# Attention steps: queries made one tile ahead, and the postponed-row jobs split into finer stages, with buffer counts rebalanced

A Trainium2 kernel in Tile, reviewed for correctness before it was run.

## The reference

~~~python
import numpy as np
import jax
import jax.numpy as jnp
def _softmax(x, axis=-1):
    return jax.nn.softmax(x, axis=axis)
def _gelu(x):
    return jax.nn.gelu(x, approximate=True)
def _silu(x):
    return jax.nn.silu(x)
def _sigmoid(x):
    return jax.nn.sigmoid(x)
def _layernorm(x, axis=-1, eps=1e-5):
    m = jnp.mean(x, axis=axis, keepdims=True)
    v = jnp.var(x, axis=axis, keepdims=True)
    return (x - m) / jnp.sqrt(v + eps)
def _scatter_add(tgt, idx, src, axis=0):
    return tgt.at[idx].add(src)
def _segment_sum(src, seg, n):
    return jax.ops.segment_sum(src, seg, n)
kernel_name = 'mk_adj_resnorm_d4_adj_256_1f9602'
def setup_inputs(seed: int = 0):
    np.random.seed(seed)
    _w = jnp.asarray
    def _rec_inputs():
        import jax
        import jax.numpy as jnp
        _gk = jax.random.key(seed)
        x = -0.0002928 + 1 * jax.random.normal(jax.random.fold_in(_gk, 1), (4096, 256), jnp.float32)
        _a = jax.random.bernoulli(jax.random.fold_in(_gk, 2), 0.00390625, (4096, 4096))
        _a = jnp.logical_or(_a, jnp.swapaxes(_a, -1, -2))
        _a = jnp.logical_or(_a, jnp.eye(4096, dtype=bool))
        _af = _a.astype(jnp.float32)
        adj = _af
        return x, adj
    x, adj = _rec_inputs()
    def _L0_gnn_setup():
        import jax, jax.numpy as jnp
        import numpy as np
        N = 16384
        D_IN = 256
        D_OUT = 256
        EDGE_P = 0.002
        key = jax.random.key(seed)
        k1, k2, k3 = jax.random.split(key, 3)
        x = jax.random.normal(k1, (N, D_IN), dtype=jnp.float32)
        adj = (jax.random.uniform(k2, (N, N), dtype=jnp.float32) < EDGE_P).astype(jnp.float32)
        W = jax.random.normal(k3, (2 * D_IN, D_OUT), dtype=jnp.float32) * (1.0 / np.sqrt(2 * D_IN))
        b = jnp.zeros((D_OUT,), dtype=jnp.float32)
        return {'x': x, 'adj': adj, 'W': W, 'b': b}
    _L0_gnn_all = _L0_gnn_setup()
    _L0_gnn_in = {k: v for k, v in _L0_gnn_all.items() if k in ('W', 'b', )}
    del _L0_gnn_all
    def _L1_gnn_setup():
        import jax, jax.numpy as jnp
        import numpy as np
        D_IN = 256
        D_ATTN = 64
        STEPS = 2
        TOP_P = 0.9
        TAU = 1.0
        LN_EPS = 1e-05
        N_NODES = 8192
        def _top_p_attention(X, W1, W2, W3):
            q = X @ W1.T @ W2.T
            k = X @ W3.T
            logits = q @ k.T / TAU
            probs = jax.nn.softmax(logits, axis=-1)
            idx = jnp.argsort(-probs, axis=-1)
            sp = jnp.take_along_axis(probs, idx, axis=-1)
            cs = jnp.cumsum(sp, axis=-1)
            keep_sorted = cs - sp < TOP_P
            rows = jnp.arange(probs.shape[0])[:, None]
            mask = jnp.zeros(probs.shape, dtype=bool).at[rows, idx].set(keep_sorted)
            A = probs * mask
            return A / jnp.maximum(A.sum(-1, keepdims=True), 1e-12)
        key = jax.random.key(seed)
        ks = jax.random.split(key, 8)
        N, d, da, steps = (N_NODES, D_IN, D_ATTN, STEPS)
        X = jax.random.normal(ks[0], (N, d), dtype=jnp.float32)
        S = jax.random.uniform(ks[1], (N, N), dtype=jnp.float32)
        W1 = jax.random.normal(ks[2], (da, d), dtype=jnp.float32) / np.sqrt(d)
        W2 = jax.random.normal(ks[3], (da, da), dtype=jnp.float32) / np.sqrt(da)
        W3 = jax.random.normal(ks[4], (da, d), dtype=jnp.float32) / np.sqrt(d)
        U1 = jax.random.normal(ks[5], (steps, d, d), dtype=jnp.float32) / np.sqrt(d)
        U2 = jax.random.normal(ks[6], (steps, d, d), dtype=jnp.float32) / np.sqrt(d)
        ln_g = jnp.ones((d,), dtype=jnp.float32)
        ln_b = jnp.zeros((d,), dtype=jnp.float32)
        return {'X': X, 'S': S, 'W1': W1, 'W2': W2, 'W3': W3, 'U1': U1, 'U2': U2, 'ln_g': ln_g, 'ln_b': ln_b}
    _L1_gnn_all = _L1_gnn_setup()
    _L1_gnn_in = {k: v for k, v in _L1_gnn_all.items() if k in ('W1', 'W2', 'W3', 'U1', 'U2', 'ln_g', 'ln_b', )}
    del _L1_gnn_all
    def _L2_gnn_setup():
        import jax, jax.numpy as jnp
        import numpy as np
        N = 8192
        D = 256
        OUT = 256
        AVG_DEG = 32
        key = jax.random.key(seed)
        k1, k2, k3, k4, k5 = jax.random.split(key, 5)
        node_features = jax.random.normal(k1, (N, D), dtype=jnp.float32)
        edge_features = jax.random.normal(k2, (N, N), dtype=jnp.float32)
        u = jax.random.uniform(k3, (N, N), dtype=jnp.float32)
        adj = jnp.where(u < AVG_DEG / N, 1.0, 0.0).astype(jnp.float32)
        stdv = 1.0 / np.sqrt(OUT)
        weight = jax.random.uniform(k4, (2 * D + 1, OUT), minval=-stdv, maxval=stdv, dtype=jnp.float32)
        bias = jax.random.uniform(k5, (OUT,), minval=-stdv, maxval=stdv, dtype=jnp.float32)
        return {'node_features': node_features, 'edge_features': edge_features, 'adj': adj, 'weight': weight, 'bias': bias}
    _L2_gnn_all = _L2_gnn_setup()
    _L2_gnn_in = {k: v for k, v in _L2_gnn_all.items() if k in ('weight', 'bias', )}
    del _L2_gnn_all
    def _L3_gnn_setup():
        import jax, jax.numpy as jnp
        import numpy as np
        N = 8192
        IN_DIM = 256
        OUT_DIM = 256
        key = jax.random.key(seed)
        k1, k2, k3, k4 = jax.random.split(key, 4)
        x = jax.random.normal(k1, (N, IN_DIM), dtype=jnp.float32)
        adj = jax.random.uniform(k2, (N, N), dtype=jnp.float32)
        bound = 1.0 / np.sqrt(IN_DIM)
        W = jax.random.uniform(k3, (IN_DIM, OUT_DIM), dtype=jnp.float32, minval=-bound, maxval=bound)
        b = jax.random.uniform(k4, (OUT_DIM,), dtype=jnp.float32, minval=-bound, maxval=bound)
        return {'x': x, 'adj': adj, 'W': W, 'b': b}
    _L3_gnn_all = _L3_gnn_setup()
    _L3_gnn_in = {k: v for k, v in _L3_gnn_all.items() if k in ('W', 'b', )}
    del _L3_gnn_all
    return {
        "x": x,
        "adj": adj,
        "L0_gnn_W": _L0_gnn_in["W"],
        "L0_gnn_b": _L0_gnn_in["b"],
        "L1_gnn_W1": _L1_gnn_in["W1"],
        "L1_gnn_W2": _L1_gnn_in["W2"],
        "L1_gnn_W3": _L1_gnn_in["W3"],
        "L1_gnn_U1": _L1_gnn_in["U1"],
        "L1_gnn_U2": _L1_gnn_in["U2"],
        "L1_gnn_ln_g": _L1_gnn_in["ln_g"],
        "L1_gnn_ln_b": _L1_gnn_in["ln_b"],
        "L2_gnn_weight": _L2_gnn_in["weight"],
        "L2_gnn_bias": _L2_gnn_in["bias"],
        "L3_gnn_W": _L3_gnn_in["W"],
        "L3_gnn_b": _L3_gnn_in["b"],
    }
def reference(x, adj, L0_gnn_W, L0_gnn_b, L1_gnn_W1, L1_gnn_W2, L1_gnn_W3, L1_gnn_U1, L1_gnn_U2, L1_gnn_ln_g, L1_gnn_ln_b, L2_gnn_weight, L2_gnn_bias, L3_gnn_W, L3_gnn_b):
    import jax
    import jax.numpy as jnp
    def _L0_gnn_ref(x, adj, W, b):
        import jax, jax.numpy as jnp
        import numpy as np
        N = 16384
        D_IN = 256
        D_OUT = 256
        EDGE_P = 0.002
        deg = jnp.sum(adj, axis=1, keepdims=True)
        agg = adj @ x / jnp.maximum(deg, 1.0)
        h = jnp.concatenate([x, agg], axis=-1)
        return jax.nn.relu(h @ W + b)
    def _L1_gnn_ref(X, S, W1, W2, W3, U1, U2, ln_g, ln_b):
        import jax, jax.numpy as jnp
        import numpy as np
        D_IN = 256
        D_ATTN = 64
        STEPS = 2
        TOP_P = 0.9
        TAU = 1.0
        LN_EPS = 1e-05
        N_NODES = 8192
        def _top_p_attention(X, W1, W2, W3):
            q = X @ W1.T @ W2.T
            k = X @ W3.T
            logits = q @ k.T / TAU
            probs = jax.nn.softmax(logits, axis=-1)
            idx = jnp.argsort(-probs, axis=-1)
            sp = jnp.take_along_axis(probs, idx, axis=-1)
            cs = jnp.cumsum(sp, axis=-1)
            keep_sorted = cs - sp < TOP_P
            rows = jnp.arange(probs.shape[0])[:, None]
            mask = jnp.zeros(probs.shape, dtype=bool).at[rows, idx].set(keep_sorted)
            A = probs * mask
            return A / jnp.maximum(A.sum(-1, keepdims=True), 1e-12)
        N = X.shape[0]
        R = S + jnp.eye(N, dtype=X.dtype)
        R = R / R.sum(-1, keepdims=True)
        Z = jnp.zeros_like(X)
        Xf = X
        Xa = X
        for n in range(STEPS):
            A = _top_p_attention(Xa, W1, W2, W3)
            Xf = R @ Xf
            Xa = A @ Xa
            Z = Z + Xf @ U1[n].T + Xa @ U2[n].T
        h = X + Z
        mu = h.mean(-1, keepdims=True)
        var = jnp.mean((h - mu) ** 2, axis=-1, keepdims=True)
        return (h - mu) / jnp.sqrt(var + LN_EPS) * ln_g + ln_b
    def _L2_gnn_ref(node_features, edge_features, adj, weight, bias):
        import jax, jax.numpy as jnp
        import numpy as np
        N = 8192
        D = 256
        OUT = 256
        AVG_DEG = 32
        neighbor_node_features = adj @ node_features
        neighbor_edge_features = jnp.einsum('ij,ji->i', adj, edge_features)[:, None]
        support = jnp.concatenate((node_features, neighbor_node_features, neighbor_edge_features), axis=1)
        return support @ weight + bias
    def _L3_gnn_ref(x, adj, W, b):
        import jax, jax.numpy as jnp
        import numpy as np
        N = 8192
        IN_DIM = 256
        OUT_DIM = 256
        n = adj.shape[0]
        A_hat = adj + jnp.eye(n, dtype=adj.dtype)
        degree = A_hat.sum(axis=1)
        d_inv_sqrt = degree ** (-0.5)
        A_norm = A_hat * d_inv_sqrt[:, None] * d_inv_sqrt[None, :]
        out = A_norm @ x
        out = out @ W + b
        return jax.nn.relu(out)
    x = _layernorm(x + _L0_gnn_ref(x, adj, L0_gnn_W, L0_gnn_b), axis=-1)
    x = _layernorm(x + _L1_gnn_ref(x, adj, L1_gnn_W1, L1_gnn_W2, L1_gnn_W3, L1_gnn_U1, L1_gnn_U2, L1_gnn_ln_g, L1_gnn_ln_b), axis=-1)
    x = _layernorm(x + _L2_gnn_ref(x, adj, adj, L2_gnn_weight, L2_gnn_bias), axis=-1)
    x = _layernorm(x + _L3_gnn_ref(x, adj, L3_gnn_W, L3_gnn_b), axis=-1)
    return x
~~~

## The kernel before

This version passed the check below.

Parts that the change does not touch are left out, as marked.

~~~python
import math
from contextlib import ExitStack
import numpy as np
import concourse.bass as bass
import concourse.tile as tile
from concourse import mybir
from concourse.masks import make_identity
from concourse._compat import with_exitstack
F32 = mybir.dt.float32
I32 = mybir.dt.int32
U8 = mybir.dt.uint8
F32R = mybir.dt.float32r
AF = mybir.ActivationFunctionType
ALU = mybir.AluOpType
AX = mybir.AxisListType
PSUM = bass.MemoryType.PSUM
DRAM = bass.MemoryType.DRAM
P = 128
D = 256
DA = 64
STEPS = 2
TOP_P = 0.9
LN_EPS = 1e-5
UPPER = -4096
BITS_HI = 0x3F800001
ALL_BITS = 30
NG = 16
PROBES = 5
LATER = (1, 4)
KEPT = 16
MATCHES_LATER = 3
MATCHES = 1
PAD = 8 * MATCHES_LATER
AIM = 0.65
TINY = 1e-18
@with_exitstack
def gnn_stack(ctx, tc, x, adjt, adjn, w0, b0, w1, w2t, w3t, u1t, u2t, ln_g, ln_b, w2, b2, w3, b3, out):
    nc = tc.nc
    N = x.shape[0]
    NT = N // P
    LC = min(512, N)
    NLC = N // LC
    JP = min(8, NT)
    NJP = NT // JP
    J0 = min(4, NT)
    BITS_LO = int(np.array(0.09 / N, np.float32).view(np.int32))
    const = ctx.enter_context(tc.tile_pool(name="const", bufs=1))
    xpool = ctx.enter_context(tc.tile_pool(name="xpool", bufs=1))
    hpool = ctx.enter_context(tc.tile_pool(name="hpool", bufs=1))
    work = ctx.enter_context(tc.tile_pool(name="work", bufs=2))
    dram = ctx.enter_context(tc.tile_pool(name="dram", bufs=1, space=DRAM))
    ps_two = ctx.enter_context(tc.tile_pool(name="ps_two", bufs=1, space=PSUM))
    ps_acc = ctx.enter_context(tc.tile_pool(name="ps_acc", bufs=1, space=PSUM))
    ps_tr = ctx.enter_context(tc.tile_pool(name="ps_tr", bufs=2, space=PSUM))
    ps_lg = ctx.enter_context(tc.tile_pool(name="ps_lg", bufs=2, space=PSUM))
    mm_bank = ps_two.tile([P, 2, D], F32, name="mm_bank")
    acc_bank = ps_two.tile([P, 2, D], F32, name="acc_bank")
# ... lines 58 to 61 left out
    def load_bcast(pool, src, name):
        t = pool.tile([P, src.shape[0]], F32, name=name)
# ... lines 64 to 66 left out
    kS = keys.enter_context(tc.tile_pool(name="keys", bufs=1)).tile([P, N], F32R, name="kS")
    ident = const.tile([P, P], F32, name="ident")
    make_identity(nc, ident)
    ones_col = const.tile([P, 1], F32, name="ones_col")
    nc.vector.memset(ones_col, 1.0)
    mhalf = const.tile([P, 1], F32, name="mhalf")
    nc.vector.memset(mhalf, -0.5)
    rs = const.tile([P, NT], F32, name="rs")
    dinv = const.tile([P, NT], F32, name="dinv")
    nef = const.tile([P, NT], F32, name="nef")
    wq_sb = const.tile([P, 2, 2 * DA], F32, name="wq_sb")
    w3t_sb = const.tile([P, 2, 2 * DA], F32, name="w3t_sb")
    x1_d = dram.tile([N, D], F32, name="x1_d")
    x1b_d = dram.tile([N, D], F32, name="x1b_d")
    x2_d = dram.tile([N + P, D], F32, name="x2_d")
    x3_d = dram.tile([N, D], F32, name="x3_d")
    xa_d = dram.tile([N + P, D], F32, name="xa_d")
    xf_d = dram.tile([N, D], F32, name="xf_d")
    list_d = [dram.tile([N + P, 1], I32, name=f"list{n}_d") for n in range(STEPS)]
    h_d = dram.tile([N + P, D], F32, name="h_d")
    k_d = dram.tile([N + P, P], F32, name="k_d")
# ... lines 88 to 91 left out
    def load_w(pool, src, name):
        t = pool.tile([P, src.shape[0] // P, src.shape[1]], F32, name=name)
        nc.scalar.dma_start(t, src.rearrange("(c p) o -> p c o", p=P))
        return t
    def adj_piece(pool, src, it, c, tag, jp=JP, bufs=4):
        t = pool.tile([P, jp, P], F32R, tag=tag, name=f"{tag}_{it}_{c}", bufs=bufs)
# ... lines 98 to 103 left out
    def load_halves(scratch, src, queue):
        xh = hpool.tile([P, NT, 2 * D], F32R, tag="H", name="xh")
        W = J0 * D
        for c in range(NT // J0):
# ... lines 108 to 113 left out
            split(up.bitcast(I32), xh[:, s, :], t)
        return xh
    def adj_matmul(pool, acc, it, halves, jp, each=None):
        for c in range(NT // jp):
# ... lines 118 to 123 left out
    def transposed(*srcs):
        n = 2 * len(srcs)
        ps = ps_tr.tile([P, 4, P], F32, tag="tr", name="tr")
# ... lines 127 to 129 left out
        t = work.tile([P, 4, P], F32, tag="xt", name="xt")
        nc.scalar.copy(t[:, :n, :], ps[:, :n, :])
        return t
    def ln_stats(t):
        st = work.tile([P, 6], F32, tag="bn6", name="bn6")
        nc.vector.bn_stats(st, t)
        mv = work.tile([P, 2], F32, tag="bn2", name="bn2")
        nc.vector.bn_aggr(mv, st)
        ve = work.tile([P, 1], F32, tag="ve", name="ve")
        nc.vector.tensor_scalar(ve, mv[:, 1:2], LN_EPS, None, op0=ALU.add)
        r = work.tile([P, 1], F32, tag="rstd", name="rstd")
        nc.gpsimd.tensor_tensor(r, ve, mhalf, op=ALU.pow)
        return mv, r
    def ln_apply(dst, t, stats):
        mv, r = stats
        nc.vector.tensor_scalar(dst, t, mv[:, 0:1], r, op0=ALU.subtract, op1=ALU.mult)
    def upper(ps):
        up = work.tile([P, P], I32, tag="upk", name="upk", bufs=1)
        nc.vector.tensor_scalar(up, ps.bitcast(I32), UPPER, None, op0=ALU.bitwise_and)
        return up.bitcast(F32)
    def make_keys(xt, dst):
        ps = half("mm")
# ... lines 152 to 156 left out
    with tc.tile_pool(name="l0", bufs=1) as l0, tc.tile_pool(name="l0w", bufs=2) as l0w:
        x0h = load_halves(l0.tile([P, 4 * J0 * D], F32, name="scratch"), x, nc.scalar)
# ... lines 159 to 161 left out
        w1_sb = l0.tile([DA, D], F32, name="w1_sb")
        nc.scalar.dma_start(w1_sb, w1)
        w2t_sb = l0.tile([DA, DA], F32, name="w2t_sb")
# ... lines 165 to 172 left out
        x1 = xpool.tile([P, NT, D], F32, tag="X", name="x1")
        def l0_main(it):
            acc = ps_acc.tile([P, 512], F32, tag=("acc", "nef")[it % 2], name="acc")
            W = J0 * P
            sums = l0w.tile([P, W], F32, tag="sums", name="sums")
            def partial(c, a):
                a = a.bitcast(F32).rearrange("p j i -> p (j i)")
                for k in range(0, JP * P, W):
                    if c == 0 and k == W:
                        nc.vector.tensor_add(sums, a[:, :W], a[:, W : 2 * W])
                    elif c > 0:
                        nc.vector.tensor_add(sums, sums, a[:, k : k + W])
                if c + 1 == NJP:
                    for k in (W // 2, W // 4):
                        nc.vector.tensor_add(sums[:, :k], sums[:, :k], sums[:, k : 2 * k])
            adj_matmul(l0w, acc, it, lambda jt: x0h[:, jt, :], JP, partial)
            return acc, sums
        def l0_degrees(it, sums):
            pd = half("acc")
            nc.tensor.matmul(pd[:, 0:1], sums[:, :P], ones_col, start=True, stop=True)
            deg = pd[:, 0:1]
            rd = work.tile([P, 1], F32, tag="rdeg", name="rdeg")
            nc.vector.tensor_scalar(rd, deg, 1.0, None, op0=ALU.max)
            nc.vector.reciprocal(rd, rd)
            d1 = work.tile([P, 1], F32, tag="deg1", name="deg1")
            nc.vector.tensor_scalar(d1, deg, 1.0, None, op0=ALU.add)
            nc.vector.reciprocal(rs[:, it : it + 1], d1)
            nc.gpsimd.tensor_tensor(dinv[:, it : it + 1], d1, mhalf, op=ALU.pow)
            return rd
        def l0_agg(acc, rd):
            agg = l0w.tile([P, D], F32, tag="agg", name="agg")
            nc.scalar.activation(agg, acc[:, :D], AF.Copy, scale=rd)
            nc.vector.scalar_tensor_tensor(agg, acc[:, D:], rd, agg, op0=ALU.mult, op1=ALU.add)
            return agg
        def l0_end(it, agg):
            xi = l0w.tile([P, D], F32, tag="x0i", name="x0i")
# ... lines 209 to 213 left out
            t = l0w.tile([P, D], F32, tag="t", name="t")
# ... lines 215 to 217 left out
            x1b = l0w.tile([P, D], F32, tag="x1b", name="x1b")
            nc.vector.tensor_add(x1b, x1[:, it, :], lb_sb)
            nc.sync.dma_start(rows(x1_d, it), x1[:, it, :])
            nc.sync.dma_start(rows(x1b_d, it), x1b)
        def l0_keys(it):
# ... lines 223 to 233 left out
    with tc.tile_pool(name="l1", bufs=1, reuse_waits="tile") as l1:
        cur = {"late": False, "n": 0, "nef_done": False}
        FIRST = [[range(k * NT // 16, (k + 1) * NT // 16) for k in range(2)]]
        FIRST.append([range(5 * NT // 32, 8 * NT // 32), range(8 * NT // 32, 11 * NT // 32)])
        ones_sq = l1.tile([P, P], F32, name="ones_sq")
        nc.vector.memset(ones_sq, 1.0)
        before = l1.tile([P, P], F32, name="before")
        nc.gpsimd.affine_select(before, ones_sq, pattern=[[1, P]], compare_op=ALU.is_gt, fill=0.0, base=0,
                                channel_multiplier=-1)
        ident_r = l1.tile([P, P], F32R, name="ident_r")
        nc.vector.tensor_copy(ident_r, ident)
        upto = l1.tile([P, PAD], F32, name="upto")
        nc.gpsimd.iota(upto, pattern=[[1, PAD]], base=0, channel_multiplier=0, allow_small_or_imprecise_dtypes=True)
        spare = l1.tile([P, 1], F32, name="spare")
        nc.gpsimd.iota(spare, pattern=[[0, 1]], base=N, channel_multiplier=1, allow_small_or_imprecise_dtypes=True)
        spare0 = l1.tile([P, 1], F32, name="spare0")
        nc.vector.memset(spare0, 0.0)
        blank = l1.tile([P, NT], I32, name="blank")
# ... lines 252 to 254 left out
        def load_u(n):
            for name, src in (("u1", u1t), ("u2", u2t)):
                t = l1.tile([P, 2, D], F32, tag=name, name=name)
                nc.scalar.dma_start(t, src[n].rearrange("(c p) o -> p c o", p=P))
                cur[name] = t
        def query(xi):
            xt = transposed(xi)
            ps = half("mm")
            for c in range(2):
                nc.tensor.matmul(ps[:, :P], wq_sb[:, c, :], xt[:, c, :], start=(c == 0), stop=(c == 1))
            up = upper(ps[:, :P])
            q = [work.tile([P, P], F32R, tag=f"q{k}", name=f"q{k}") for k in range(2)]
            nc.scalar.copy(q[0], up)
            nc.vector.tensor_sub(q[1], ps[:, :P], up)
            return q
        def first_queries(src):
            qs = []
            for i in range(2):
                t = work.tile([P, D], F32, tag="h", name="xq")
                nc.sync.dma_start(t, rows(src, i))
                qs.append(query(t))
            return qs
        def logits_chunk(l, q, c):
            s = slice(c * LC, (c + 1) * LC)
            pl = ps_lg.tile([P, 512], F32, tag="lg", name="lg")
            for k in range(2):
                nc.tensor.matmul(pl[:, :LC], q[k], kS[:, s], start=(k == 0), stop=(k == 1))
            nc.scalar.copy(l[:, s], pl[:, :LC])
        def logits_in(l):
            nc.vector.memset(l[:, N:], -1.0)
            return l
        def small(tag, w=1, dt=F32, bufs=2):
            if cur["late"]:
                return cur["lw"].tile([P, w], dt, tag=tag, name=f"{tag}_l", bufs=2 if w == 1 else 1)
            return work.tile([P, w], dt, tag=tag, name=tag, bufs=bufs)
        GW = max(N // NG, 8)
# ... lines 291 to 294 left out
        NQ = 4
        QW = N // NQ
        spare_row = l1.tile([P, 4 * QW], U8, name="spare_row")
        no_e = spare_row[:, 4 * P : 4 * P + QW]
        def sparse(st):
            return cur["n"] == 0 and st["tile"] is not None
        def exp_rows(st):
            e = st["e"][:, :N]
            st["z"] = z = small("z")
            if sparse(st):
# ... lines 305 to 308 left out
                nc.vector.tensor_reduce(z, zq, axis=AX.X, op=ALU.add)
            else:
                nc.scalar.activation(e, e, AF.Exp, bias=st["m"], scale=1.0, accum_out=z)
            st["thr"] = small("thr")
# ... lines 313 to 324 left out
        def bracket(st):
# ... lines 326 to 333 left out
            for k in range(PROBES):
                if k == 0:
                    nc.vector.memset(pr[:, 0:1], (BITS_LO + BITS_HI) // 2)
                else:
                    a, b, c = small("pa"), small("pb"), small("pc")
                    nc.vector.tensor_sub(a, mass[id(hi)], thr)
# ... lines 340 to 353 left out
                nc.vector.copy_predicated(hi, f.to_broadcast([P, 2]), pr)
                yield
            st["base"] = mass[id(hi)]
            st["cand"] = cand = small("cand", 8 * ngr, bufs=1)
            for c in range(NQ):
                part = spare_row.bitcast(F32)[:, :QW]
                q = slice(c * QW, (c + 1) * QW)
                nc.vector.scalar_tensor_tensor(part, e[:, q], hi[:, 0:1].bitcast(F32), e[:, q], op0=ALU.is_lt, op1=ALU.mult)
                groups(part, cand[:, c * 8 * ngr // NQ : (c + 1) * 8 * ngr // NQ], ngr // NQ)
                yield
        def tops(st, rounds):
            cand = st["cand"]
            W = 8 * rounds
            st["top"] = top = small("top", W + 1)
            nc.vector.tensor_reduce(top[:, W:], cand.rearrange("p (g k) -> p g k", k=8)[:, :, 7], axis=AX.X, op=ALU.max)
            if sparse(st):
                st["at"] = small("cols", W, mybir.dt.uint32)
            for r in range(rounds):
                t8 = top[:, 8 * r : 8 * r + 8]
                nc.vector.max(t8, cand)
                if sparse(st):
                    nc.vector.max_index(st["at"][:, 8 * r : 8 * r + 8], t8, st["e"][:, :N])
                if r + 1 < rounds:
                    nc.vector.match_replace(cand, t8, cand, -3e38)
        def pick(st, rounds):
            top, thr, base = st["top"], st["thr"], st["base"]
            W = 8 * rounds
            cs = small("cs", W + 1)
            if base is None:
                nc.vector.memset(cs[:, 0:1], 0.0)
                te = small("te", W + 1)
                nc.scalar.activation(te, top, AF.Exp, bias=st["m"], scale=1.0)
            else:
                nc.vector.tensor_copy(cs[:, 0:1], base)
                te = top
            nc.vector.memset(cs[:, W:], 3e38)
            nc.vector.tensor_tensor_scan(cs[:, 1:W], te[:, : W - 1], te[:, : W - 1], cs[:, 0:1], op0=ALU.add, op1=ALU.max)
            under, part = small("under", W), small("part", W)
            count = small("count")
            nc.vector.tensor_scalar(under, cs[:, :W], thr, 0.0, op0=ALU.is_lt, op1=ALU.add, accum_out=count)
            nc.vector.scalar_tensor_tensor(part, cs[:, 1:], thr, under, op0=ALU.is_ge, op1=ALU.mult)
            st["t"] = t = small("t_thr")
            nc.vector.scalar_tensor_tensor(part, part, 1.0, te[:, :W], op0=ALU.mult, op1=ALU.mult, accum_out=t)
            st["left"] = left = small("left")
            nc.vector.tensor_scalar(part, te[:, :W], t, 0.0, op0=ALU.is_ge, op1=ALU.add, accum_out=left)
            nc.vector.tensor_sub(left, left, count)
            st["bad"] = bad = small("bad")
            nc.vector.tensor_tensor(bad, te[:, W - 1 : W], te[:, W:], op=ALU.max)
            nc.vector.tensor_tensor(bad, bad, t, op=ALU.is_ge)
            most = 0.0 if sparse(st) else 8.0 * (MATCHES if base is None else MATCHES_LATER)
            nc.vector.scalar_tensor_tensor(bad, left, most, bad, op0=ALU.is_gt, op1=ALU.max)
            if sparse(st):
# ... lines 406 to 417 left out
        def flag(st):
            pb = half("mm")
            later = st.get("later")
            if later is None:
                nc.tensor.matmul(pb[:1, 0:1], st["bad"], ones_col, start=True, stop=True)
                st["nb"] = small("nbad", 1, I32)[:1, :]
                nc.scalar.copy(st["nb"], pb[:1, :1])
                return
            nc.tensor.matmul(pb[:, 0:1], ones_sq, st["bad"], start=True, stop=True)
            nc.tensor.matmul(pb[:, 1:2], before, st["bad"], start=True, stop=True)
            sofar, slot = small("sofar"), small("slot")
            nc.vector.tensor_add(sofar, later["base"], pb[:, 0:1])
            at, ids = small("at", 1, I32, 4), small("ids", 1, I32, 4)
            nc.vector.scalar_tensor_tensor(slot, pb[:, 1:2], later["base"], spare, op0=ALU.add, op1=ALU.subtract)
            nc.vector.scalar_tensor_tensor(at, slot, st["bad"], spare, op0=ALU.mult, op1=ALU.add)
            nc.vector.tensor_scalar(ids, spare, float(st["tile"] * P - N), None, op0=ALU.add)
            later["base"] = sofar
            if st["tile"] == NT - 1:
                st["to"] = to = small("to_last", 1, I32, 1)
                nc.vector.scalar_tensor_tensor(to, st["bad"], float(P), ids, op0=ALU.mult, op1=ALU.add)
            nc.gpsimd.indirect_dma_start(
                out=list_d[cur["n"]], out_offset=bass.IndirectOffsetOnAxis(ap=at[:, 0:1], axis=0), in_=ids, in_offset=None)
        def bit_by_bit(st):
            e, thr, t = st["e"][:, :N], st["thr"], st["t"]
# ... lines 442 to 466 left out
        def settle(st, loop=False):
            e, t, left = st["e"], st["t"], st["left"]
            if loop:
                bit_by_bit(st)
            elif st.get("later") is None:
                v = nc.vector.value_load(st["nb"][0:1, 0:1])
                with tc.If(v > 0):
                    bit_by_bit(st)
            M = 8 * (MATCHES if st["base"] is None else MATCHES_LATER)
            if not loop:
                go, no, match = small("go", PAD)[:, :M], small("no", PAD)[:, :M], small("match", PAD)[:, :M]
                nc.vector.tensor_scalar(go, upto[:, :M], left, None, op0=ALU.is_lt)
                nc.vector.tensor_scalar(no, go, -1.0, None, op0=ALU.add)
                nc.vector.scalar_tensor_tensor(match, go, t, no, op0=ALU.mult, op1=ALU.add)
                for k in range(0, M, 8):
                    nc.vector.match_replace(st["e"], match[:, k : k + 8], st["e"], 0.0)
                    yield
            kq = small("kq", NQ)
            for c in range(NQ):
                q = slice(c * QW, (c + 1) * QW)
                nc.vector.scalar_tensor_tensor(e[:, q], e[:, q], t, e[:, q], op0=ALU.is_ge, op1=ALU.mult,
                                               accum_out=kq[:, c : c + 1])
# ... lines 489 to 491 left out
        def gather(st, k):
            st["G"][k] = g = cur["w"].tile([P, D], F32, tag="G", name="G", bufs=8)
            nc.gpsimd.indirect_dma_start(
                out=g, out_offset=None, in_=x1_d, in_offset=bass.IndirectOffsetOnAxis(ap=st["at"][:, k : k + 1], axis=0))
        GP = LC // P
        def neighbours(n, i, g, acc_r, pn, xf):
            JA = cur["adj_blocks"]
# ... lines 499 to 512 left out
        def r_acc(i):
            return ps_acc.tile([P, 512], F32, tag=("acc", "nef")[i % 2 if cur["nef_done"] else 0], name="acc_r", bufs=1)
        def r_end(i, acc_r, pn):
            xf_new = work.tile([P, D], F32, tag="xf_new", name="xf_new", bufs=1)
            nc.scalar.activation(xf_new, acc_r[:, :D], AF.Copy, scale=rs[:, i : i + 1])
            nc.vector.scalar_tensor_tensor(xf_new, acc_r[:, D:], rs[:, i : i + 1], xf_new, op0=ALU.mult, op1=ALU.add)
            if pn is not None:
                junk = spare_row.bitcast(F32)[:, :P]
                nc.vector.scalar_tensor_tensor(junk, pn[:, :P], 1.0, ident, op0=ALU.mult, op1=ALU.mult,
                                               accum_out=nef[:, i : i + 1])
            nc.sync.dma_start(rows(xf_d, i), xf_new)
        def r_product(n, i, xf):
            acc_r, pn = r_acc(i), None
            if n == 0:
                pn = ps_acc.tile([P, 512], F32, tag="nef", name="nef_ps", bufs=1)
# ... lines 528 to 530 left out
        def pieces(n, st, nxt, ops, rs_now=()):
            G = GP
            few = st is not None and sparse(st)
            if st is not None:
                e = st["e"]
                acc_a = half("acc")
                if "xf" not in st:
                    fetch(n, st)
            with_r = st is not None and len(rs_now) > 0
            if with_r:
                i, = rs_now
                acc_r, pn = r_acc(i), None
                if n == 0:
                    pn = ps_acc.tile([P, 512], F32, tag="nef", name="nef_ps", bufs=1)
            ats = {}
            def turn(g):
                ps = ps_tr.tile([P, 4, P], F32, tag="tr", name="at_ps")
                for j in range(G):
                    nc.tensor.transpose(ps[:, j, :], e[:, (g * G + j) * P : (g * G + j + 1) * P], ident)
                at = cur["w"].tile([P, G, P], F32, tag="at", name="at", bufs=2)
                ats[g] = at
                nc.scalar.copy(at[:, :G, :], ps[:, :G, :])
            if st is not None and not few:
                turn(0)
            for g in range(NLC):
                if nxt is not None:
                    logits_chunk(nxt["e"], nxt["q"], g)
                if few:
                    per = KEPT // NLC
                    for k in range(g * per, (g + 1) * per):
                        if k % 4 == 0:
                            dg = cur["w"].tile([P, 4, P], F32, tag="at", name="dg", bufs=2)
# ... lines 563 to 567 left out
                elif st is not None:
                    if g + 1 < NLC:
                        turn(g + 1)
                    for j in range(G):
                        jt = g * G + j
                        nc.tensor.matmul(acc_a, ats[g][:, j, :], cur["xa"][:, jt, :], start=(jt == 0),
                                         stop=(jt == NT - 1))
                if with_r:
# ... lines 576 to 581 left out
            else:
                xa_new = work.tile([P, D], F32, tag="xa_new", name="xa_new", bufs=1)
                nc.scalar.activation(xa_new, acc_a, AF.Copy, scale=st["sc"])
                if n + 1 < STEPS:
                    put(xa_d, st, xa_new)
                st["xa"] = xa_new
            if with_r:
                r_end(i, acc_r, pn)
        def put(dst, st, t):
            if "to" in st:
                nc.gpsimd.indirect_dma_start(
                    out=dst, out_offset=bass.IndirectOffsetOnAxis(ap=st["to"][:, 0:1], axis=0), in_=t, in_offset=None)
            else:
                nc.sync.dma_start(rows(dst, st["tile"]), t)
        def fetch(n, st):
            i = st["tile"]
            for key, src in (("xf", xf_d), ("res", h_d if n else x1_d), ("x1", x1b_d)):
                if n == 0 and (key == "x1" or key == "res" and i is not None):
                    continue
                if i is None:
                    st[key] = gathered(src, st, key)
                else:
                    st[key] = work.tile([P, D], F32, tag=key, name=key, bufs=1)
                    nc.sync.dma_start(st[key], rows(src, i))
            if n == 0 and i is not None:
                st["res"] = cur["xa"][:, i, :]
        def gathered(src, st, tag):
            t = work.tile([P, D], F32, tag=tag, name=tag, bufs=1)
            nc.gpsimd.indirect_dma_start(
                out=t, out_offset=None, in_=src[:N, :], in_offset=bass.IndirectOffsetOnAxis(ap=st["from"][:, 0:1], axis=0))
            return t
        def mix(n, st):
            xt = transposed(st["xf"], st["xa"])
            ps = half("mm")
            for c in range(4):
                u = cur["u1" if c < 2 else "u2"]
                nc.tensor.matmul(ps, xt[:, c, :], u[:, c % 2, :], start=(c == 0), stop=(c == 3))
            h = work.tile([P, D], F32, tag="h", name="h")
            nc.vector.tensor_add(h, ps, st["res"])
            if n + 1 < STEPS:
# ... lines 622 to 626 left out
                kt = work.tile([P, P], F32, tag="kt", name="kt", bufs=1)
                nc.scalar.copy(kt[:, :DA], up[:, :DA])
                nc.vector.tensor_sub(kt[:, DA:], ps[:, DA:P], up[:, DA:])
                put(k_d, st, kt)
            return h
        def after(n, st):
            def s1():
                st["h"] = mix(n, st)
            def s2():
                h = st["h"]
                mv, r = ln_stats(h)
                nc.vector.scalar_tensor_tensor(h, h, mv[:, 0:1], cur["g"], op0=ALU.subtract, op1=ALU.mult)
                nc.vector.scalar_tensor_tensor(h, h, r, st["x1"], op0=ALU.mult, op1=ALU.add)
                ln_apply(h, h, ln_stats(h))
                put(x2_d, st, h)
            return [s1] if n + 1 < STEPS else [s1, s2]
        def take_up(n, slots, e):
            st = {"tile": None, "e": logits_in(e)}
            st["to"] = to = small("to", 1, I32)
            nc.sync.dma_start(to, list_d[n][slots, :])
            st["from"] = fr = small("from", 1, I32)
            nc.vector.tensor_scalar(fr, to, float(N - 1), None, op0=ALU.min)
            q = query(gathered(xa_d if n else x1_d, st, "xf_new"))
            for c in range(NLC):
                logits_chunk(e, q, c)
            return st
        def put_off(n, k, e, later):
            base = work.tile([P, 1], F32, tag="base", name="base", bufs=2)
            nc.vector.tensor_scalar(base, later["base"], float((k + 1) * P), None, op0=ALU.max)
            later["base"] = base
            st = take_up(n, slice(k * P, (k + 1) * P), e)
            yield st
            if n == 0:
                peak_groups(st)
                exp_rows(st)
            else:
                peak(st)
                exp_rows(st)
                yield
                yield from bracket(st)
            tops(st, 8)
            pick(st, 8)
            flag(st)
            yield
            yield from settle(st)
        def left_over(n, e, later):
            count = work.tile([P, 1], I32, tag="count_l", name="count_l", bufs=1)
            nc.vector.tensor_scalar(count, later["base"], float(P - 1 - LATER[n] * P), 0.0, op0=ALU.add, op1=ALU.max)
            nc.vector.tensor_scalar(count, count, P.bit_length() - 1, None, op0=ALU.arith_shift_right)
            v = nc.values_load(count[0:1, 0:1], min_val=0, max_val=NT - LATER[n])
            with tc.For_i(0, v, 1) as k:
                cur["late"] = True
                st = take_up(n, bass.ds(k * P + LATER[n] * P, P), e)
                peak(st)
                exp_rows(st)
                st["t"], st["left"], st["base"] = small("t_thr"), small("left"), None
                for _ in settle(st, True):
                    pass
                pieces(n, st, None, {})
# ... lines 686 to 688 left out
        def run_step(n, es):
            later = {"base": spare0}
            tiles = {}
            last = []
            jobs = []
            def advance(job):
                cur["late"] = True
                st = next(job["stages"], "end")
                cur["late"] = False
                if st == "end":
                    return True
                if st is not None:
                    job["st"] = st
                return False
            def finish(job, last):
                while not advance(job):
                    pass
                ops = {}
                for k, fs in enumerate(last):
                    ops[k + 1] = fs
                cur["late"] = True
                pieces(n, job["st"], None, ops)
                cur["late"] = False
                return [[f] for f in after(n, job["st"])]
            starts = {min((k + 1) * NT // LATER[n] - 1, NT - 2): k for k in range(LATER[n])}
            for i in range(-2, NT):
                st = tiles.pop(i, None)
                cd = tiles.get(i + 1)
                nxt = None
                if i + 2 < NT:
                    q = cur["qs"][i + 2] if i < 0 else query(cur["xa"][:, i + 2, :])
                    nxt = {"tile": i + 2, "q": q, "e": logits_in(es[i % 2]), "later": later, "G": {}}
                    tiles[i + 2] = nxt
                if i + 1 == NT:
                    for fs in last:
                        for f in fs:
                            f()
                    last = []
                    left_over(n, es[NT % 2], later)
                ops = {}
                def at(g, f, *args):
                    ops.setdefault(g, []).append(lambda: f(*args))
                for g, fs in zip((1, 2), last):
                    for f in fs:
                        at(g, f)
                if cd is not None:
                    peak_groups(cd)
                    at(1, exp_rows, cd)
                for job in jobs:
                    at(1, advance, job)
                if cd is not None:
                    rounds = 8 if n else KEPT // 8
                    at(2, tops, cd, rounds)
                    at(2, pick, cd, rounds)
                    at(4, flag, cd)
                    if n == 0:
                        for k in range(8):
                            at(4 + k // 2, gather, cd, k)
                    else:
                        at(5, lambda cd: [None for _ in settle(cd)], cd)
                for job in jobs:
                    at(6, advance, job)
                if i + 1 == NT and n == 0:
                    cur["next"] = load_halves(es[1 - NT % 2], xf_d, nc.sync)
                if i < 0:
                    now = FIRST[n][i + 2]
                else:
                    now = [i + 2] if FIRST[n][1][-1] < i + 2 < NT else []
                pieces(n, st, nxt, ops, now)
                last = [[f] for f in after(n, st)] if st is not None else []
                if i in starts:
                    k = starts[i]
                    if len(jobs) > (i == NT - 2):
                        last = finish(jobs.pop(0), last)
                    e = es[NT % 2] if k + 1 == LATER[n] else es[2]
                    jobs.append({"stages": put_off(n, k, e, later)})
            if n == 0:
                for fs in last:
                    for f in fs:
                        f()
                last = []
                cur["late"] = True
                fetch(n, jobs[0]["st"])
                cur["late"] = False
                cur["nef_done"] = True
                for i in range(FIRST[1][0][0]):
                    r_product(1, i, cur["next"])
            for job in jobs:
                last = finish(job, last)
            for fs in last:
                for f in fs:
                    f()
        for n in range(STEPS):
            cur["n"] = n
            with tc.tile_pool(name=f"step{n}", bufs=2, reuse_waits="tile") as cur["w"], \
                    tc.tile_pool(name=f"late{n}", bufs=1, reuse_waits="tile") as cur["lw"]:
                es = [cur["w"].tile([P, N + PAD], F32, tag=f"e{k}", name="e", bufs=1) for k in range(2 + n)]
                cur["adj_bufs"], cur["adj_blocks"] = (3, GP) if n else (2, 2 * GP)
                if n == 0:
                    cur["xa"] = x1
                    cur["qs"] = [query(x1[:, i, :]) for i in range(2)]
                    cur["xf"] = load_halves(es[1], x1, None)
                else:
                    cur["g"] = load_bcast(cur["lw"], ln_g, "g_sb")
                    cur["qs"] = first_queries(xa_d)
                    k_rows = es[1][:, :N].rearrange("p (t d) -> p t d", d=P)
                    for c in range(NLC):
                        s = slice(c * GP, (c + 1) * GP)
                        nc.sync.dma_start(k_rows[:, s, :], all_rows(k_d[:N, :])[:, s, :])
                        ps = ps_tr.tile([P, 4, P], F32, tag="tr", name="kt_ps")
                        for j in range(GP):
                            nc.tensor.transpose(ps[:, j, :], k_rows[:, c * GP + j, :], ident)
                        k = kS[:, c * LC : (c + 1) * LC].rearrange("p (j d) -> p j d", d=P)
                        (nc.vector.tensor_copy if c % 2 else nc.scalar.copy)(k, ps[:, :GP, :])
                    cur["xf"] = cur.pop("next")
                    cur["xa"] = xa = xpool.tile([P, NT, D], F32, tag="X", name="xa")
                    for c in range(NJP):
                        s = slice(c * JP, (c + 1) * JP)
                        nc.scalar.dma_start(xa[:, s, :], all_rows(xa_d[:N, :])[:, s, :])
                load_u(n)
                run_step(n, es)
    keys.close()
    with tc.tile_pool(name="l23", bufs=1, reuse_waits="tile") as l23:
# ... lines 812 to 816 left out
        x2h = load_halves(l23.tile([P, 4 * J0 * D], F32, name="scratch"), x2_d[:N, :], nc.sync)
        yh = [pool.tile([P, NT // 2, 2 * D], F32R, tag="X", name=f"yh{k}") for k, pool in enumerate((xpool, l23))]
        dinv2 = l23.tile([P, NT], F32, name="dinv2")
        nc.vector.tensor_mul(dinv2, dinv, dinv)
        def main(it, halves):
            acc = ps_acc.tile([P, 512], F32, tag=("acc", "nef")[it % 2], name="acc")
            adj_matmul(l23, acc, it, halves, JP)
            return acc
        def l2_end(it, acc):
            nn = l23.tile([P, D], F32, tag="agg", name="agg", bufs=2)
            nc.scalar.copy(nn, acc[:, :D])
            nc.vector.tensor_add(nn, nn, acc[:, D:])
            xi = l23.tile([P, D], F32, tag="res", name="x2i", bufs=2)
# ... lines 830 to 835 left out
            t = l23.tile([P, D], F32, tag="t", name="t", bufs=2)
            nc.vector.scalar_tensor_tensor(t, w2e_sb, nef[:, it : it + 1], ps, op0=ALU.mult, op1=ALU.add)
            nc.vector.tensor_add(t, t, xi)
            x3 = l23.tile([P, D], F32, tag="h", name="x3", bufs=2)
            ln_apply(x3, t, ln_stats(t))
            nc.sync.dma_start(rows(x3_d, it), x3)
            y = l23.tile([P, 1, D], F32, tag="y", name="y", bufs=2)
            nc.vector.tensor_scalar(y[:, 0, :], x3, dinv[:, it : it + 1], None, op0=ALU.mult)
            up = l23.tile([P, 1, D], I32, tag="up", name="up", bufs=2)
            split(up, yh[2 * it // NT][:, it % (NT // 2), None, :], y)
        def l3_end(it, acc):
            x3 = l23.tile([P, D], F32, tag="res", name="x3i", bufs=2)
            nc.sync.dma_start(x3, rows(x3_d, it))
            a = l23.tile([P, D], F32, tag="agg", name="agg", bufs=2)
# ... lines 850 to 856 left out
            t = l23.tile([P, D], F32, tag="t", name="t", bufs=2)
            nc.vector.tensor_add(t, ps, b3_sb)
            nc.vector.scalar_tensor_tensor(t, t, 0.0, x3, op0=ALU.max, op1=ALU.add)
            o = l23.tile([P, D], F32, tag="h", name="o", bufs=2)
            ln_apply(o, t, ln_stats(t))
            nc.sync.dma_start(rows(out, it), o)
        for halves, end in ((lambda jt: x2h[:, jt, :], l2_end), (lambda jt: yh[2 * jt // NT][:, jt % (NT // 2), :], l3_end)):
            acc = None
            for it in range(NT):
# ... lines 866 to 870 left out
def kernel(x, adj, L0_gnn_W, L0_gnn_b, L1_gnn_W1, L1_gnn_W2, L1_gnn_W3, L1_gnn_U1, L1_gnn_U2,
# ... lines 872 to 898 left out
    for name, a in ins.items():
        a = np.ascontiguousarray(a)
        arrays[f"in_{name}"] = a
        args.append(nc.dram_tensor(f"in_{name}", a.shape, mybir.dt.from_np(a.dtype), kind="ExternalInput").ap())
    out = nc.dram_tensor("out", (n, D), F32, kind="ExternalOutput").ap()
    with tile.TileContext(nc) as tc:
        gnn_stack(tc, *args, out)
    r = run_bass_kernel_spmd(nc, [arrays], core_ids=[0])
    return r.results[0]["out"][::-1]
~~~

## The change

The change takes the query projection off the start of each tile's turn. The query for tile i+3 is made at slot 6 of turn i, so the logits of the next turn can begin at once. The job for postponed rows now fetches its rows early, makes its query in a later stage and its logits in another, so its DMA and matmuls overlap with ordinary tiles. The query tags get a third buffer, and six short-lived scratch tags drop to one buffer to pay for it.

~~~diff
--- before.py
+++ after.py
@@ -262,9 +262,9 @@
             ps = half("mm")
             for c in range(2):
                 nc.tensor.matmul(ps[:, :P], wq_sb[:, c, :], xt[:, c, :], start=(c == 0), stop=(c == 1))
             up = upper(ps[:, :P])
-            q = [work.tile([P, P], F32R, tag=f"q{k}", name=f"q{k}") for k in range(2)]
+            q = [work.tile([P, P], F32R, tag=f"q{k}", name=f"q{k}", bufs=3) for k in range(2)]
             nc.scalar.copy(q[0], up)
             nc.vector.tensor_sub(q[1], ps[:, :P], up)
             return q
         def first_queries(src):
@@ -359,9 +359,10 @@
                 part = spare_row.bitcast(F32)[:, :QW]
                 q = slice(c * QW, (c + 1) * QW)
                 nc.vector.scalar_tensor_tensor(part, e[:, q], hi[:, 0:1].bitcast(F32), e[:, q], op0=ALU.is_lt, op1=ALU.mult)
                 groups(part, cand[:, c * 8 * ngr // NQ : (c + 1) * 8 * ngr // NQ], ngr // NQ)
-                yield
+                if c > 0:
+                    yield
         def tops(st, rounds):
             cand = st["cand"]
             W = 8 * rounds
             st["top"] = top = small("top", W + 1)
@@ -377,9 +378,9 @@
                     nc.vector.match_replace(cand, t8, cand, -3e38)
         def pick(st, rounds):
             top, thr, base = st["top"], st["thr"], st["base"]
             W = 8 * rounds
-            cs = small("cs", W + 1)
+            cs = small("cs", W + 1, bufs=1)
             if base is None:
                 nc.vector.memset(cs[:, 0:1], 0.0)
                 te = small("te", W + 1)
                 nc.scalar.activation(te, top, AF.Exp, bias=st["m"], scale=1.0)
@@ -387,9 +388,9 @@
                 nc.vector.tensor_copy(cs[:, 0:1], base)
                 te = top
             nc.vector.memset(cs[:, W:], 3e38)
             nc.vector.tensor_tensor_scan(cs[:, 1:W], te[:, : W - 1], te[:, : W - 1], cs[:, 0:1], op0=ALU.add, op1=ALU.max)
-            under, part = small("under", W), small("part", W)
+            under, part = small("under", W, bufs=1), small("part", W, bufs=1)
             count = small("count")
             nc.vector.tensor_scalar(under, cs[:, :W], thr, 0.0, op0=ALU.is_lt, op1=ALU.add, accum_out=count)
             nc.vector.scalar_tensor_tensor(part, cs[:, 1:], thr, under, op0=ALU.is_ge, op1=ALU.mult)
             st["t"] = t = small("t_thr")
@@ -473,9 +474,9 @@
                 with tc.If(v > 0):
                     bit_by_bit(st)
             M = 8 * (MATCHES if st["base"] is None else MATCHES_LATER)
             if not loop:
-                go, no, match = small("go", PAD)[:, :M], small("no", PAD)[:, :M], small("match", PAD)[:, :M]
+                go, no, match = (small(k, PAD, bufs=1)[:, :M] for k in ("go", "no", "match"))
                 nc.vector.tensor_scalar(go, upto[:, :M], left, None, op0=ALU.is_lt)
                 nc.vector.tensor_scalar(no, go, -1.0, None, op0=ALU.add)
                 nc.vector.scalar_tensor_tensor(match, go, t, no, op0=ALU.mult, op1=ALU.add)
                 for k in range(0, M, 8):
@@ -639,23 +640,28 @@
                 nc.vector.scalar_tensor_tensor(h, h, r, st["x1"], op0=ALU.mult, op1=ALU.add)
                 ln_apply(h, h, ln_stats(h))
                 put(x2_d, st, h)
             return [s1] if n + 1 < STEPS else [s1, s2]
-        def take_up(n, slots, e):
+        def take_rows(n, slots, e):
             st = {"tile": None, "e": logits_in(e)}
             st["to"] = to = small("to", 1, I32)
             nc.sync.dma_start(to, list_d[n][slots, :])
             st["from"] = fr = small("from", 1, I32)
             nc.vector.tensor_scalar(fr, to, float(N - 1), None, op0=ALU.min)
-            q = query(gathered(xa_d if n else x1_d, st, "xf_new"))
+            return st, gathered(xa_d if n else x1_d, st, "xf_new")
+        def all_logits(st, q):
             for c in range(NLC):
-                logits_chunk(e, q, c)
-            return st
+                logits_chunk(st["e"], q, c)
         def put_off(n, k, e, later):
             base = work.tile([P, 1], F32, tag="base", name="base", bufs=2)
             nc.vector.tensor_scalar(base, later["base"], float((k + 1) * P), None, op0=ALU.max)
             later["base"] = base
-            st = take_up(n, slice(k * P, (k + 1) * P), e)
+            st, xg = take_rows(n, slice(k * P, (k + 1) * P), e)
+            yield
+            q = query(xg)
+            if n:
+                yield
+            all_logits(st, q)
             yield st
             if n == 0:
                 peak_groups(st)
                 exp_rows(st)
@@ -675,9 +681,10 @@
             nc.vector.tensor_scalar(count, count, P.bit_length() - 1, None, op0=ALU.arith_shift_right)
             v = nc.values_load(count[0:1, 0:1], min_val=0, max_val=NT - LATER[n])
             with tc.For_i(0, v, 1) as k:
                 cur["late"] = True
-                st = take_up(n, bass.ds(k * P + LATER[n] * P, P), e)
+                st, xg = take_rows(n, bass.ds(k * P + LATER[n] * P, P), e)
+                all_logits(st, query(xg))
                 peak(st)
                 exp_rows(st)
                 st["t"], st["left"], st["base"] = small("t_thr"), small("left"), None
                 for _ in settle(st, True):
@@ -715,10 +722,9 @@
                 st = tiles.pop(i, None)
                 cd = tiles.get(i + 1)
                 nxt = None
                 if i + 2 < NT:
-                    q = cur["qs"][i + 2] if i < 0 else query(cur["xa"][:, i + 2, :])
-                    nxt = {"tile": i + 2, "q": q, "e": logits_in(es[i % 2]), "later": later, "G": {}}
+                    nxt = {"tile": i + 2, "q": cur["qs"].pop(0), "e": logits_in(es[i % 2]), "later": later, "G": {}}
                     tiles[i + 2] = nxt
                 if i + 1 == NT:
                     for fs in last:
                         for f in fs:
@@ -746,9 +752,13 @@
                             at(4 + k // 2, gather, cd, k)
                     else:
                         at(5, lambda cd: [None for _ in settle(cd)], cd)
                 for job in jobs:
+                    if n and i + 1 == NT:
+                        at(4, advance, job)
                     at(6, advance, job)
+                if 0 < i + 2 < NT - 1:
+                    at(6, lambda i: cur["qs"].append(query(cur["xa"][:, i + 3, :])), i)
                 if i + 1 == NT and n == 0:
                     cur["next"] = load_halves(es[1 - NT % 2], xf_d, nc.sync)
                 if i < 0:
                     now = FIRST[n][i + 2]
@@ -761,8 +771,10 @@
                     if len(jobs) > (i == NT - 2):
                         last = finish(jobs.pop(0), last)
                     e = es[NT % 2] if k + 1 == LATER[n] else es[2]
                     jobs.append({"stages": put_off(n, k, e, later)})
+                    if i < NT - 2:
+                        advance(jobs[-1])
             if n == 0:
                 for fs in last:
                     for f in fs:
                         f()
~~~

## The check

The check is the build for the chip, then a run in the instruction-level simulator with its race detector on. The run must end, and the outputs must be finite and agree with the reference within bounds. The ways it can end:

A. it passes
B. a data race: two accesses to the same memory (SBUF, PSUM or DRAM) that nothing orders, a PSUM bank conflict among them
C. a semaphore race: a wait that different increments can meet, or an increment or clear that is not ordered with a wait and can change what the wait sees
D. deadlock or hang: instructions wait on each other for ever, whether the build finds the cycle, the simulator stops, or the run times out
E. NaN or inf turns up in an output or on the way
F. wrong values: finite, but they differ from the reference by more than the check allows
G. a read of memory that was never written or still holds another tile's data, or an access out of bounds
H. the build refuses the kernel: no space, an operand or instruction that the hardware rules do not allow, or a check of the builder such as low-precision accumulation
I. the chip stops the program with an error

## The review, before the run

**Query queue.** `cur["qs"]` starts with two entries. Pops run for i = -2..29, which is 32 pops. Appends run under `0 < i + 2 < NT - 1`, so i = -1..28, which is 30 appends for tiles 2..31. Tile i+3 is appended in turn i and popped in turn i+1, so order and count agree. `at` binds `i` as an argument, so there is no late-binding fault. In step 1 the tile `xa` is loaded before `run_step`, so the read at i = -1 follows its DMA.

**Slots of q0/q1 (`bufs=3`).** In turn 8 of step 1, q(10) is live through g = 7. The job's query is made at slot 1 and its last reader is `all_logits` at slot 6. q(11) is made after that in the same slot. At most three are live in program order, so no allocation waits on a later instruction. `left_over` runs at i = 31, when the list is empty.

**`xf_new` (one buffer).** It is shared by `r_end` and `gathered(..., "xf_new")`, and the gathered rows now live across a yield.
- Jobs started at i = 7, 15, 23: the rows are gathered after that turn's `pieces`. They are read by `query(xg)` at slot 1 of the next turn, before the next `r_end`.
- The job started at i = 30 is not advanced early (`if i < NT - 2`), so `left_over` can use the slot in its loop. The rows are then gathered at slot 1 of turn 31 and read at slot 4 (step 1) or 6 (step 0). `now` is empty in that turn, so no `r_end` intervenes.

**Stage counts.**
- Step 1 before: 1+1+5+4+1+3 = 15 visible yields.
- Step 1 now: 3+1+5+3+1+3 = 16, with one advance at creation. Sixteen further advances over eight turns reach the end as before.
- The third job has 1+14 advances by i = 30 and gains three at i = 31. An exhausted generator returns "end" again.
- Step 0: slot 1 gathers, and slot 6 makes query and logits and yields `st`. `fetch(n, jobs[0]["st"])` therefore finds its key.

**Postponed list.** `later["base"]` is raised at the end of turn 7 instead of slot 1 of turn 8. The nearest flags are at slot 4 of turns 7 and 8, so the same flags precede the read of `list_d`. The final job still takes its base after `left_over`.

**e buffers.** `es[2]` is rewritten only after `finish` has emitted the old job's product. At i = 31 the job uses `es[0]`, tile 31 uses `es[1]`, and `left_over` is done with `es[0]`.

**PSUM.** Each query emits its two matmuls on `mm_bank` together. The open `acc_a` group is in `acc_bank`, another bank, so the query's `start=True` cannot clear its written-bits. The Trainium skill's "PSUM — Partial Sum Buffer" gives the zero region as the written bank and quadrants. Both halves of `mm_bank` are one tensor and stay ordered.

**Single-buffered scratch.** `cs` and `under` are consumed inside the shown part of `pick`. `go`, `no` and `match` are consumed by the match replacements. Jobs use the `lw` pool, where wide tags already had one buffer. `part` in `bracket` is `spare_row`, whose reuse without a yield is ordered on the vector engine.

**Space.** The two query tags add 2 × 512 = 1024 bytes per partition. Dropping one buffer returns 260 (`cs`) + 256 + 256 + 3 × 96 = 1060 bytes, or 1088 with 32-byte rounding. The total does not grow, provided no unseen line asks for these tags with two buffers.

**Numerics.** Operands and arithmetic are unchanged; only the order of emission moves.

The least trusted place is the space and lifetime of `part` and `under`. The sparse tail of `pick` is not shown, and a tile kept there for the next turn would tighten slots.

A 0.86, B 0.01, C 0.01, D 0.04, E 0.01, F 0.02, G 0.01, H 0.04, I 0.00

Forecast: A

## The result

The version passed the check. It also gave the right result on a Trainium2 chip.

## An earlier try

An earlier version of this change deadlocked:

~~~text
DeadlockException: Deadlock detected!
Tile x1_15862 (needed by I-15863, InstDMACopy from kernel.py::606) is waiting for a slot of tag 'x1' (without tag= or offset=, a tile's tag is its name) of pool 'work' (bufs=1); all of that tag's slots are held by x1_15629.
Tile u1_15106 (needed by I-15107, InstDMACopy from kernel.py::258) is waiting for a slot of tag 'u1' (without tag= or offset=, a tile's tag is its name) of pool 'l1' (bufs=1); all of that tag's slots are held by u1_3515.
Tile u2_15108 (needed by I-15109, InstDMACopy from kernel.py::258) is waiting for a slot of tag 'u2' (without tag= or offset=, a tile's tag is its name) of pool 'l1' (bufs=1); all of that tag's slots are held by u2_3517.
Tile G_14309 (needed by I-14312, InstDMACopy from kernel.py::495) is waiting for a slot of tag 'G' (without tag= or offset=, a tile's tag is its name) of pool 'step0' (bufs=8); all of that tag's slots are held by G_13843, G_13847, G_13853, G_13857, G_13865, G_13869, G_13875, G_13879.
[cut]
~~~

From that version to this one:

~~~diff
--- before.py
+++ after.py
@@ -747,36 +747,39 @@
                     at(2, tops, cd, rounds)
                     at(2, pick, cd, rounds)
                     at(4, flag, cd)
                     if n == 0:
                         for k in range(8):
                             at(4 + k // 2, gather, cd, k)
                     else:
                         at(5, lambda cd: [None for _ in settle(cd)], cd)
                 for job in jobs:
+                    if n and i + 1 == NT:
+                        at(4, advance, job)
                     at(6, advance, job)
                 if 0 < i + 2 < NT - 1:
                     at(6, lambda i: cur["qs"].append(query(cur["xa"][:, i + 3, :])), i)
                 if i + 1 == NT and n == 0:
                     cur["next"] = load_halves(es[1 - NT % 2], xf_d, nc.sync)
                 if i < 0:
                     now = FIRST[n][i + 2]
                 else:
                     now = [i + 2] if FIRST[n][1][-1] < i + 2 < NT else []
                 pieces(n, st, nxt, ops, now)
                 last = [[f] for f in after(n, st)] if st is not None else []
                 if i in starts:
                     k = starts[i]
                     if len(jobs) > (i == NT - 2):
                         last = finish(jobs.pop(0), last)
                     e = es[NT % 2] if k + 1 == LATER[n] else es[2]
                     jobs.append({"stages": put_off(n, k, e, later)})
-                    advance(jobs[-1])
+                    if i < NT - 2:
+                        advance(jobs[-1])
             if n == 0:
                 for fs in last:
                     for f in fs:
                         f()
                 last = []
                 cur["late"] = True
                 fetch(n, jobs[0]["st"])
                 cur["late"] = False
                 cur["nef_done"] = True
~~~

## Which parts matter

Each of these was run through the same check:

- the change without its part at lines 266 to 363 (from `q = [work.tile([P, P], F32R, tag=f"q{k}", name=f"q{k}") for k in range`) of the kernel before: passed the check
- the change without its part at lines 381 to 391 (from `cs = small("cs", W + 1)`) of the kernel before: was refused by the build ("ValueError: Not enough space for pool "late0" with 3.09375 kb per partition, max_allocated=0 in MemoryType.SB. There was 2.59375 kb per partition left /   Pool allocated at kernel.py:796 /   line 917, in kernel: gnn_stack(tc, *args, out)")

## Why

Sizes: N = 4096, so NT = 32 and NLC = 8.

**The single `xf_new` slot.** This is the place where the order matters most. `gathered(xa_d if n else x1_d, st, "xf_new")` takes a tag with `bufs=1`, and the job now holds that tile across a `yield` until `query(xg)`.

The earlier try called `advance(jobs[-1])` unconditionally. In step 0, `LATER[0]` is 1, so the only job starts at `min(32 - 1, 30)` = 30. Code order in that try was:

1. At the end of turn 30, the job's gather writes `xf_new`. This tile is the holder.
2. At the head of turn 31, `left_over` calls `take_rows`, which wants `xf_new` again. This is the waiter. Its `query` then transposes into a `"tr"` tile.
3. At slot 1 of turn 31, the job's `query(xg)` reads the holder by transposing into another `"tr"` tile.

The waiter needs step 3 to release the slot. Tiles of tag `"tr"` are first written in code order, so step 3 stays behind the `"tr"` tile of step 2, which needs the waiter. That is a cycle.

`if i < NT - 2` removes it. The last job is first advanced at slot 1 of turn 31, after `left_over` in code. Jobs started at 7, 15 and 23 are read at slot 1 of the next turn, ahead of the next `r_end`.

The printed deadlock lines fit a block in step 0: tag `G` waits in pool `'step0'`, and `u1`, `u2` and `x1` are needed by loads of step 1. No printed line names `xf_new`, and the message is cut, so the cycle is read from the code. The repair also added `at(4, advance, job)`, and the two edits were not run apart. The second carries `if n`, so it cannot be what frees step 0.

**The query queue.** Two entries, 30 appends (i = -1 to 28) and 32 pops balance. An append guard that stopped one turn earlier would make the last `pop(0)` fail on an empty list (not run).

**The third `q` buffer.** It is not needed for a pass: the change without its part at lines 266 to 363 passed. In code order no more than two are live: the job's query is last read by `all_logits` at slot 6, before the next tile's query is made in that same slot, so beside the current tile's query one buffer is free again. The same run restored the fourth `yield`, which puts the job's later stages one advance later; `while not advance(job)` in `finish` takes up any remainder.

**Space.** Without `bufs=1` on `cs`, `under` and `part`, the build refused pool `"late0"`: it asked for 3.09375 kb with 2.59375 kb left, 512 bytes short. Those three tags return about 772 bytes per partition, so the full change fits with under 300 bytes to spare. The added `q` buffers cost 1024. Whether the `go`, `no` and `match` reduction is also needed was not run.

**One buffer for that scratch.** The shown uses of `cs`, `under` and `part` sit inside `pick`, and `go`, `no` and `match` are finished within `settle`. The lines left out of `pick` are covered only by the pass itself.

**Numbers.** The operands are unchanged. `later["base"]` is raised after the flags of turn 7 and before those of turn 8, as before.

The evidence does not settle whether the extra advance at slot 4 does anything beyond pacing.

## On a chip

This version also gave the right result on a Trainium2 chip, so for that run nothing is left open. The Trainium skill's "PSUM — Partial Sum Buffer" says the PSUM status bits persist from the kernel that ran before; the shown accumulation groups begin with `start=True`, `start=(c == 0)` or a like form. How the timing compares rests on nothing shown.

## The review in hindsight

The forecast of A was right. The step that decided it was the `xf_new` paragraph: it followed the gathered rows across the new yield for every job, and saw that the job started at i = 30 "is not advanced early (`if i < NT - 2`), so `left_over` can use the slot in its loop". That condition is what the earlier try lacked when it deadlocked.

The space sum also held up. It set 1024 added bytes against 1060 returned, and the run without the `cs`, `under` and `part` reduction was refused for space. Naming space among the least trusted places was sound.

One flaw is small. The least trusted place could have included `xf_new`, where, by the reading above, a single guard separates the build from a cycle. On the queries, the review showed that three buffers are enough, which is true, but it did not ask whether two would be; the run with two passed.

## What to carry to other kernels

When a tile from a one-buffer tag is made to live across a stage boundary, list every other writer of that tag that comes between its write and its last read in code order, run-time loops included. If the later writer's work precedes the first tile's reader on another shared tag, the build can deadlock. A wait on an instruction later in code is not by itself a cycle; look for what that instruction waits on in turn. When buffers are added in a nearly full memory, count the bytes of each tag that pays for them, because a pool opened later may be the one refused.
